# A change to a kernel

A Trainium2 kernel in raw Bass. Each change is traced through the code before it is run; then its result is given, and at the end why.

## The inputs

From the reference program:

~~~python
kernel_name = 'mk_decoder_preln_d2_seqx_r8_73dbb5'
~~~

The reference program's inputs, by name, type and shape:

~~~text
x: float32 [16, 56, 256]
ctx_2048: float32 [16, 1500, 256]
mask_BxSx4224_bf0: bool [16, 56, 528]
L0_attn_W_qkv: float32 [8192, 256]
L0_attn_W_z: float32 [4096, 256]
L0_attn_W_b: float32 [32, 256]
L0_attn_W_a: float32 [32, 256]
L0_attn_conv_w: float32 [8192, 4]
L0_attn_dt_bias: float32 [32]
L0_attn_A_log: float32 [32]
L0_attn_norm_w: float32 [128]
L0_attn_W_out: float32 [256, 4096]
L0_xattn_wq: float32 [256, 256]
L0_xattn_wk: float32 [256, 256]
L0_xattn_wv: float32 [256, 256]
L0_xattn_wo: float32 [256, 256]
L0_ffn_gate_w: float32 [8, 256]
L0_ffn_w1: float32 [8, 512, 256]
L0_ffn_w2: float32 [8, 256, 512]
L0_ffn_w3: float32 [8, 512, 256]
L1_attn_Wq: float32 [256, 256]
L1_attn_bq: float32 [256]
L1_attn_Wk: float32 [128, 256]
L1_attn_bk: float32 [128]
L1_attn_Wv: float32 [128, 256]
L1_attn_bv: float32 [128]
L1_attn_Wo: float32 [256, 256]
L1_attn_bo: float32 [256]
L1_attn_rand_matrix: float32 [8, 16]
L1_xattn_Wq: float32 [256, 2048]
L1_xattn_Wk: float32 [256, 512]
L1_xattn_Wv: float32 [256, 512]
L1_xattn_Wo: float32 [2048, 256]
L1_xattn_q_norm_w: float32 [128]
L1_xattn_k_norm_w: float32 [128]
L1_ffn_W_r: float32 [8, 256]
L1_ffn_b_r: float32 [8]
L1_ffn_W1: float32 [1024, 256]
L1_ffn_b1: float32 [1024]
L1_ffn_W2: float32 [256, 1024]
L1_ffn_b2: float32 [256]
L1_ffn_A1: float32 [8, 8, 256]
L1_ffn_B1: float32 [8, 1024, 8]
L1_ffn_A2: float32 [8, 8, 1024]
L1_ffn_B2: float32 [8, 256, 8]
~~~

## The kernel

This version passes the check below. Parts that the changes do not touch are left out, as marked.

~~~python
from collections import namedtuple
from contextlib import ExitStack
import numpy as np
import concourse.bass as bass
from concourse import mybir
F32 = mybir.dt.float32
F32R = mybir.dt.float32r
ALU = mybir.AluOpType
ACT = mybir.ActivationFunctionType
AX = mybir.AxisListType
BATCH, SEQ, HID = 16, 56, 256
PAIRS = BATCH // 2
PT = 2 * SEQ
# ... lines 14 to 18 left out
SPLIT_TERMS = ((0, 0), (0, 1), (1, 0))
# ... lines 20 to 24 left out
SYS = PAIRS * GV
UNITS = PAIRS * GV // 4
BLK = SEQ // 2
CTX, KT = 1500, 125
NKT = CTX // KT
KS = 500
# ... lines 31 to 37 left out
XH, XKV, XD = 16, 4, 128
XG = XH // XKV
GDN_BATCHES = 3
class Shared:
    pass
def sb(nc, ctx, name, shape, dt=F32):
    return ctx.enter_context(nc.sbuf_tensor(f"{name}_sb", list(shape), dt))
# ... lines 45 to 50 left out
def sems(nc, ctx, tag, names, pairs="", slots=""):
    ctx.callback(nc.all_engine_barrier)
    found = [sem(nc, ctx, f"{tag}_{n}") for n in names.split()]
    found += [[sem(nc, ctx, f"{tag}_{n}{j}") for j in range(2)] for n in pairs.split()]
    found += [[sem(nc, ctx, f"{tag}_{n}{j}") for j in range(ContextValues.SLOTS)] for n in slots.split()]
    return namedtuple("Semaphores", f"{names} {pairs} {slots}")(*found)
def load_constants(nc, k, t):
    with ExitStack() as ctx:
# ... lines 59 to 66 left out
        def _(pool):
            nc.gpsimd.memset(k.ones[:], 1.0).then_inc(s.filled, 1)
# ... lines 69 to 80 left out
def layernorm(nc, k, tag, loads, early=()):
    with ExitStack() as ctx:
# ... lines 83 to 88 left out
        s = sems(nc, ctx, tag, "loaded stats meanvar var_ready rstd_ready xn_ready turned copied")
# ... lines 90 to 98 left out
        def _(dve):
# ... lines 100 to 107 left out
            for p in range(PAIRS):
                nc.vector.tensor_scalar(xn[:, p, :], k.x[:, p, :], meanvar[:, p, 0:1], rstd[:, p:p + 1],
                                        ALU.subtract, ALU.mult).then_inc(s.xn_ready, 1)
            for b in (1, 3):
                dve.wait_ge(s.turned, b + 1)
                nc.vector.tensor_copy(k.xnT[:, b % CC, (b // CC) * HALF:(b // CC + 1) * HALF],
                                      ps[:, b, 0:HALF]).then_inc(s.copied, 1)
# ... lines 115 to 129 left out
        def _(act):
            for b in (0, 2):
                act.wait_ge(s.turned, b + 1)
                nc.scalar.copy(k.xnT[:, b % CC, (b // CC) * HALF:(b // CC + 1) * HALF],
                               ps[:, b, 0:HALF]).then_inc(s.copied, 1)
def overlap_view(tensor, base, count, width):
    first = tensor[:, base, 0:width]
# ... lines 137 to 194 left out
def gdn_project(nc, k, t, grp, s, ctx):
# ... lines 196 to 288 left out
    def _(dve):
# ... lines 290 to 314 left out
        def values(h, n, tiles):
            dve.wait_ge(s.roots, 2 * n + 2)
            for q in tiles:
                dve.wait_ge(s.v_turned[h % 2], 4 * (grp * 2 + h // 2) + q + 1)
                nc.vector.tensor_tensor(k.v[:, h * VPK + q // 2, (q % 2) * HPAIRS:(q % 2 + 1) * HPAIRS, :],
                                        psv[0:PT, q % 2, :].rearrange("q (p d) -> q p d", p=HPAIRS),
                                        nk[:, (q % 2) * HPAIRS:(q % 2 + 1) * HPAIRS].unsqueeze(2)
                                        .broadcast_to([PT, HPAIRS, 128]), ALU.mult).then_inc(s.v_done, 1)
# ... lines 323 to 350 left out
class ContextValues:
    SLOTS = 3
    def __init__(self, nc, k, t, s, ctx, tag, ps, batch, tiles_before):
        self.nc, self.k, self.t, self.s, self.ps = nc, k, t, s, ps
        self.batch, self.before = batch, tiles_before
# ... lines 356 to 360 left out
    def load(self, act, y):
        if y >= self.SLOTS:
            act.wait_ge(self.s.v_ps, self.before + 2 * (y - self.SLOTS + 1))
        src = self.t["c_ctxT"][self.batch + y // (NKT // 2)]
        lo = y % (NKT // 2) * 2 * KT
        act.dma_start(self.raw[:, y % self.SLOTS], src[:, :, lo:lo + 256]).then_inc(self.s.v_raw[y % self.SLOTS], 16)
    def product(self, pe, x, uses_before):
        y = x // 2
        slot = y % self.SLOTS
        if x % 2 == 0:
            pe.wait_ge(self.s.v_raw[slot], uses_before * 16 + 16 * (y // self.SLOTS + 1))
# ... lines 372 to 377 left out
    def evict(self, act, x, tiles):
# ... lines 379 to 381 left out
        self.nc.scalar.copy(self.stage[:, x % 2, :], self.ps[:, x % 2, :]).then_inc(self.s.v_staged, 1)
# ... lines 383 to 390 left out
def gdn_systems_and_solve(nc, k, t, grp, s, ctx):
# ... lines 392 to 405 left out
    TILES = GDN_BATCHES * NKT
# ... lines 407 to 438 left out
    def _(pool):
        with pool.Fori(0, PAIRS) as p:
            for j in range(2):
                pool.wait_ge(s.emm[j], grp * PAIRS + p)
                nc.gpsimd.tensor_tensor(urhs[:, j], k.upto[:].unsqueeze(1).broadcast_to([PT, 4, PT]),
                                        k.logdecay[:, p, bass.ds(grp * GV + j * 4, 4)].unsqueeze(2)
                                        .broadcast_to([PT, 4, PT]), ALU.mult).then_inc(s.u_ready[j], 1)
# ... lines 446 to 449 left out
        ones = k.ones[0:2 * SYS, 0:2 * BLK].rearrange("m (b r) -> m b r", b=2)
        nc.gpsimd.tensor_tensor(flat(tsys[:])[:, :, 0:BLK * BLK:BLK + 1], ones, ones, ALU.mult).then_inc(s.t_zero, 1)
# ... lines 452 to 495 left out
    def _(dve):
        nc.vector.memset(dec[0][:, :, 0:1], 1.0).then_inc(s.lead, 1)
        nc.vector.memset(dec[1][:, :, 0:1], 1.0).then_inc(s.lead, 1)
        nc.vector.tensor_tensor(cs[:].rearrange("q p (h e) -> q p h e", e=VPK),
                                k.beta[:, :, bass.ds(grp * GV, GV)].rearrange("q p (h e) -> q p h e", e=VPK),
                                k.rnk2[:].rearrange("q h p -> q p h").unsqueeze(3)
                                .broadcast_to([PT, PAIRS, GK, VPK]), ALU.mult).then_inc(s.lead, 1)
# ... lines 503 to 527 left out
def gdn_output(nc, k, t, grp, s, ctx):
# ... lines 529 to 554 left out
    def _(sp):
        sp.dma_start(wo[:], t["gdn_wo"][grp]).then_inc(s.wo_in, 16)
# ... lines 557 to 620 left out
    def _(act):
        for i in range(UNITS + 6):
            u = i
            if u < UNITS:
# ... lines 625 to 627 left out
                nc.scalar.copy(y[:, u % 3, :], ps[0:PT, Y[u % 2], :]).then_inc(s.y_ready, 1)
# ... lines 629 to 633 left out
            if u == 0:
                act.wait_ge(s.wo_in, 16 * grp + 16)
                nc.scalar.mul(wo[:], wo[:], k.normw[:]).then_inc(s.wo_scaled, 1)
            u = i - 5
            if 0 <= u < UNITS:
# ... lines 639 to 641 left out
                nc.scalar.copy(ogT[:, u % 2, :], ps[:, T, 0:4 * PT]).then_inc(s.ogT, 1)
    @block.vector
    def _(dve):
        nc.vector.tensor_copy(rq[:].rearrange("q p (h e) -> q p h e", e=VPK),
                              k.rnq[:].rearrange("q h p -> q p h").unsqueeze(3)
                              .broadcast_to([PT, PAIRS, GK, VPK])).then_inc(s.rq, 1)
# ... lines 648 to 650 left out
        for i in range(UNITS + 6):
            u = i
            if u < UNITS:
# ... lines 654 to 657 left out
                nc.vector.tensor_tensor(quad(d[:, u % 2, :]), k.v[:, q * 4:q * 4 + 4, p, :], quad(ps[0:PT, Y[u % 2], :]),
                                        ALU.subtract).then_inc(s.d_ready, 1)
# ... lines 660 to 707 left out
        k.after = sb(nc, ctx, "after", [PT, PT])
# ... lines 709 to 737 left out
def context_projections(nc, k, t):
    with ExitStack() as ctx:
# ... lines 740 to 748 left out
        def _(pool):
            nc.gpsimd.memset(k.qP[:, :, :, SEQ:], 0.0).then_inc(s.padded, 1)
# ... lines 751 to 770 left out
        def evacuate(eng, n, copy, scaled):
            eng.wait_ge(s.product, n + 1)
            done = (s.even, s.odd)[n % 2]
            if n < 4:
                f, half = n // 2, n % 2
                scaled(k.qP[:, f, half * PAIRS:(half + 1) * PAIRS, 0:SEQ],
                       ps[:, n, 0:HALF].rearrange("d (b n) -> d b n", n=SEQ), 1 / 16).then_inc(done, 1)
            elif n < 8:
                copy(k.knT[:, n // 2 % 2, n % 2 * HALF:(n % 2 + 1) * HALF], ps[:, n, 0:HALF]).then_inc(done, 1)
            else:
                copy(k.vnew[:, 2 * (n - 8):2 * (n - 8) + 2, :].rearrange("q b d -> q (b d)"),
                     ps[0:SEQ, n % 8, :]).then_inc(done, 1)
# ... lines 783 to 790 left out
def context_softmax(nc, k, t):
# ... lines 792 to 794 left out
    QT = 4
    LATER = PAIRS - 2
    with ExitStack() as ctx:
# ... lines 798 to 804 left out
        ps_s = pb(nc, ctx, "cs_ps_s", 4)
        ps_t = pb(nc, ctx, "cs_ps_t", 2)
        ps_o = pb(nc, ctx, "cs_ps_o", 1)
        ps_x = pb(nc, ctx, "cs_ps_x", 1)
        s = sems(nc, ctx, "cs", "scored negmax exped turned act_copied dve_copied rtotal pv o_ready o_turned oT_ready "
# ... lines 810 to 814 left out
        def _(sp):
            for p in range(2, PAIRS):
                loads = list(context_loads(k, t, p))
                sp.wait_ge(s.scored, p - 1)
# ... lines 819 to 824 left out
        def _(pe):
            def scores(p, spans):
# ... lines 827 to 835 left out
                if 3 in spans:
# ... lines 837 to 842 left out
                    last.then_inc(s.scored, 1)
# ... lines 844 to 893 left out
        def copy_probs(eng, copy, p, r, copied):
# ... lines 895 to 897 left out
            copy(pT[0:n, tiles[0]:tiles[-1] + 1, :].rearrange("q i n -> q (i n)"),
                 ps_t[0:n, r % 2, 0:len(tiles) * 128]).then_inc(copied, 1)
# ... lines 900 to 914 left out
        def _(dve):
            for i in range(PAIRS + 2):
# ... lines 917 to 930 left out
                if new is not None:
                    dve.wait_ge(s.scored, new + 1)
                    nc.vector.tensor_reduce(negmax[:, new % 2:new % 2 + 1], ps_s[:, :, 0:SPAN], AX.XY, ALU.max,
                                            negate=True).then_inc(s.negmax, 1)
                if old is not None:
# ... lines 936 to 940 left out
                    nc.vector.tensor_scalar_mul(o[:], ps_o[:, 0, 0:HID], rtotal[:, j:j + 1]).then_inc(s.o_ready, 1)
# ... lines 942 to 963 left out
def context_attention(nc, k, t):
    with ExitStack() as ctx:
# ... lines 966 to 971 left out
        k.ca = sems(nc, ctx, "ca", "", pairs="t_in n_in")
        context_projections(nc, k, t)
        context_softmax(nc, k, t)
def route(nc, k, tag, norm_tag, weight, bias, experts=8, loads=(), awaited=None,
          pool_work=None, act_work=None):
    N = PAIRS * experts
    with ExitStack() as ctx:
# ... lines 979 to 990 left out
        before = sb(nc, ctx, f"{tag}_before", [PT, N, experts])
# ... lines 992 to 1002 left out
        def _(sp):
            for dst, src, loaded in loads:
                sp.dma_start(dst, src).then_inc(loaded, 16)
            if awaited is not None:
# ... lines 1007 to 1024 left out
        def _(dve):
            count = [0]
            def wait_all():
                dve.wait_ge(s.chain, count[0])
            def step(ins):
# ... lines 1030 to 1061 left out
def expert_weights(nc, k):
    with ExitStack() as ctx:
# ... lines 1064 to 1069 left out
        def _(dve):
# ... lines 1071 to 1077 left out
            nc.vector.tensor_tensor(k.wfull[:], picked[:], rtotal[:].unsqueeze(2)
                                    .broadcast_to([PT, PAIRS, E0]), ALU.mult).then_inc(s.done, 1)
def swiglu_split(nc, k, s, pool, e, j, step):
# ... lines 1081 to 1085 left out
    if step % 2 == 0:
        nc.gpsimd.tensor_tensor(high, k.raw[:, cols], k.ones[:, 0:1].broadcast_to([128, high.shape[1]]),
                                ALU.mult).then_inc(s.split, 1)
    else:
        pool.wait_ge(s.split, SPLITS * e + step)
        nc.gpsimd.tensor_tensor(low, k.raw[:, cols], high, ALU.subtract).then_inc(s.split, 1)
def swiglu_experts(nc, k, t, s):
    FT = F0 // 128
    W13 = CC * F0
    with ExitStack() as ctx:
# ... lines 1096 to 1109 left out
        def _(sp):
            for e in range(1, E0):
                sp.wait_ge(s.split, SPLITS * e)
                sp.dma_start(k.raw[:], t["s_w"][e]).then_inc(s.raw_in, 16)
        @block.tensor
        def _(pe):
            with pe.Fori(0, E0 // 2) as i:
                for j in range(2):
                    e = i * 2 + j
                    pe.wait_ge(s.split, SPLITS * e + 2)
# ... lines 1120 to 1130 left out
                    pe.wait_ge(s.split, SPLITS * e + 4)
                    for p in range(PAIRS):
# ... lines 1133 to 1141 left out
                        last.then_inc(s.used[j], 1)
        @block.scalar
        def _(act):
            with act.Fori(0, E0 // 2) as i:
                for j in range(2):
                    e = i * 2 + j
                    for q in range(Q + 1):
# ... lines 1149 to 1153 left out
                        if q == 1:
                            act.wait_ge(s.used[j], PAIRS * i)
                        if q:
                            act.wait_ge(s.hidden, Q * e + q)
                            nc.scalar.copy(tile(hs[:, j, 0], q - 1), hid[:, (q - 1) % 2, :]).then_inc(s.high, 1)
        @block.vector
        def _(dve):
            with dve.Fori(0, E0 // 2) as i:
                for j in range(2):
                    e = i * 2 + j
                    for q in range(Q + 1):
# ... lines 1165 to 1170 left out
                        if q:
                            dve.wait_ge(s.high, Q * e + q)
                            nc.vector.tensor_tensor(tile(hs[:, j, 1], q - 1), hid[:, (q - 1) % 2, :],
                                                    tile(hs[:, j, 0], q - 1), ALU.subtract).then_inc(s.low, 1)
                    for p in range(PAIRS):
                        dve.wait_ge(s.used[j], PAIRS * i + p + 1)
# ... lines 1177 to 1180 left out
        def _(pool):
            def turn(i, last):
                for j in range(2):
                    e = i * 2 + j
                    if not (last and j == 1):
                        pool.wait_ge(s.used[1 - j], PAIRS * (i + j))
# ... lines 1187 to 1191 left out
def routed_swiglu(nc, k, t):
    with ExitStack() as ctx:
# ... lines 1194 to 1201 left out
        s = sems(nc, ctx, "sw", "raw_in split first_high x_split upped gated hidden high low added", pairs="used")
        W13 = 2 * CC * F0
        first = ((k.xs[:, 0], k.xs[:, 1], k.xnT[:]), (k.ws[:, 0, 0, 0:W13], k.ws[:, 0, 1, 0:W13], k.raw[:, 0:W13]),
                 (k.ws[:, 0, 0, W13:], k.ws[:, 0, 1, W13:], k.raw[:, W13:]))
        def high_parts(act):
            for high, low, src in first:
                if src is first[1][2]:
                    act.wait_ge(s.raw_in, 16)
                nc.scalar.copy(high, src).then_inc(s.first_high, 1)
        def low_parts(pool):
            for n, (high, low, src) in enumerate(first):
                pool.wait_ge(s.first_high, n + 1)
                done, by = (s.x_split, 1) if n == 0 else (s.split, 2)
                nc.gpsimd.tensor_tensor(low, src, high, ALU.subtract).then_inc(done, by)
# ... lines 1216 to 1220 left out
def feature_products(nc, k, t):
# ... lines 1222 to 1226 left out
    with ExitStack() as ctx:
# ... lines 1228 to 1249 left out
        s = sems(nc, ctx, "fp", "loaded product biased chain ssqm norm rnorm turned copied feat argued ready sined")
# ... lines 1251 to 1259 left out
        def _(pe):
# ... lines 1261 to 1270 left out
            for turn in range(PAIRS + 1):
                if turn < PAIRS:
                    if turn >= 2:
                        pe.wait_ge(s.copied, turn - 1)
# ... lines 1275 to 1282 left out
                pe.wait_ge(s.copied, p + 1)
# ... lines 1284 to 1290 left out
        def _(act):
# ... lines 1292 to 1297 left out
            for p in range(PAIRS):
# ... lines 1299 to 1301 left out
                nc.scalar.copy(rotT[:, p % 2, :], ps[:, p % 2, 0:3 * PT]).then_inc(s.copied, 1)
# ... lines 1303 to 1306 left out
        def _(dve):
            count = [0]
            def step(ins):
                ins.then_inc(s.chain, 1)
                count[0] += 1
                dve.wait_ge(s.chain, count[0])
# ... lines 1313 to 1326 left out
            step(nc.vector.tensor_tensor(sq[:], rot[:], rot[:], ALU.mult))
            step(nc.vector.tensor_reduce(ssq[:], sq[:], AX.X, ALU.add))
# ... lines 1329 to 1332 left out
            nc.vector.tensor_tensor(rotn[:], rot[:], rnorm[:].unsqueeze(2).broadcast_to([PT, NH, AD]), ALU.mult)\
# ... lines 1334 to 1341 left out
            step(nc.vector.tensor_scalar(near[:], arg[:], float(1 / (2 * np.pi)), MAGIC, ALU.mult, ALU.add))
            step(nc.vector.tensor_scalar(sq[:], near[:], -MAGIC, None, ALU.add))
            step(nc.vector.scalar_tensor_tensor(out=rot[:], in0=sq[:], scalar=-TWO_PI_HI, in1=arg[:],
                                                op0=ALU.mult, op1=ALU.add))
            step(nc.vector.scalar_tensor_tensor(out=crossed[:], in0=sq[:], scalar=-TWO_PI_LO, in1=rot[:],
                                                op0=ALU.mult, op1=ALU.add))
            nc.vector.tensor_scalar(near[:], crossed[:], PI, -PI, ALU.min, ALU.max).then_inc(s.ready, 1)
def feature_mix(nc, k, t):
    QN, KN = AH * AD, AHKV * AD
    with ExitStack() as ctx:
# ... lines 1352 to 1358 left out
        FIRST = GROUPS * GDN_BATCHES + 1
        TILES = (BATCH - FIRST) * NKT
        made = ContextValues(nc, k, t, k.fv, ctx, "fm", ps_v, FIRST, NKT)
        s = sems(nc, ctx, "fm", "prod scored prod2 mixed out back turned copied")
        block = ctx.enter_context(nc.Block())
        @block.gpsimd
        def _(pool):
            for p in range(PAIRS):
                if p >= 2:
                    pool.wait_ge(s.scored, p - 1)
                feat = k.feat[:, p * QKH:(p + 1) * QKH, :]
                nc.gpsimd.tensor_tensor(prod[:, p % 2], feat[:, 0:AH, :].unsqueeze(2)
                                        .broadcast_to([PT, AH, AHKV, AD]),
                                        feat[:, AH:, :].unsqueeze(1).broadcast_to([PT, AH, AHKV, AD]),
                                        ALU.mult).then_inc(s.prod, 1)
        @block.vector
        def _(dve):
            for p in range(PAIRS):
                dve.wait_ge(s.prod, p + 1)
                nc.vector.tensor_reduce(score[:, p % 2], prod[:, p % 2], AX.X, ALU.add).then_inc(s.scored, 1)
                dve.wait_ge(s.scored, p + 1)
                dve.wait_ge(s.mixed, p)
                nc.vector.tensor_tensor(prod2[:], score[:, p % 2].unsqueeze(2).broadcast_to([PT, AH, AD, AHKV]),
                                        k.vals[:, p, :].rearrange("q (h d) -> q d h", d=AD).unsqueeze(1)
                                        .broadcast_to([PT, AH, AD, AHKV]), ALU.mult).then_inc(s.prod2, 1)
# ... lines 1384 to 1386 left out
        def _(sp):
            made.load_weights(sp)
            for p in range(PAIRS):
                sp.wait_ge(s.mixed, p + 1)
                for e in range(2):
                    sp.dma_start(k.scratch_f[2 * p + e].rearrange("h t d -> t h d"),
                                 mixed[e * SEQ:(e + 1) * SEQ, p]).then_inc(s.out, 16)
# ... lines 1394 to 1397 left out
        def _(pe):
            pe.wait_ge(k.fv.v_w, 32)
            for x in range(TILES):
                made.product(pe, x, NKT // 2 // made.SLOTS)
# ... lines 1402 to 1409 left out
        def _(act):
            for y in range(made.SLOTS):
                made.load(act, y)
            for x in range(TILES):
                made.evict(act, x, TILES)
            made.finish(act, TILES)
            for b in range(4):
                act.wait_ge(s.turned, b + 1)
                nc.scalar.mul(k.oT[:, b % CC, (b // CC) * HALF:(b // CC + 1) * HALF], ps[:, b, 0:HALF],
                              2.0 / AD).then_inc(s.copied, 1)
def feature_attention(nc, k, t):
    with ExitStack() as ctx:
# ... lines 1422 to 1426 left out
        k.scratch_f = nc.dram_tensor("scratch_f", [BATCH, AH, SEQ, AD], F32, kind="Internal").ap()
        k.fv = sems(nc, ctx, "fv", "v_w v_ps v_staged", pairs="v_out", slots="v_raw")
# ... lines 1429 to 1431 left out
def split_piece(nc, k, pool, pre, n, slot):
    pool.wait_ge(pre.raw_in, 16 * n + 16)
    nc.gpsimd.tensor_tensor(k.piece[:, slot, 0], k.raw[:], k.ones[:, 0:1].unsqueeze(2)
                            .broadcast_to([128, CC, KS]), ALU.mult).then_inc(pre.split, 1)
    pool.wait_ge(pre.split, 2 * n + 1)
    nc.gpsimd.tensor_tensor(k.piece[:, slot, 1], k.raw[:], k.piece[:, slot, 0], ALU.subtract)\
        .then_inc(pre.split, 1)
def grouped_queries(nc, k, t, pre):
    QUADS = PAIRS * XKV
    with ExitStack() as ctx:
        w = sb(nc, ctx, "gq_w", [128, CC, XH * XD])
        nw = sb(nc, ctx, "gq_nw", [128, 2])
        wraw = sb(nc, ctx, "gq_wraw", [128, CC, XKV * XD])
# ... lines 1445 to 1450 left out
        qT = sb(nc, ctx, "gq_qT", [128, 2, 2, XH, SEQ])
# ... lines 1452 to 1454 left out
        s = sems(nc, ctx, "gq", "product squared ssq mean rms normed turned weight copied")
# ... lines 1456 to 1459 left out
        def _(sp):
            sp.dma_start(k.raw[:], t["x_ctxT"][0]).then_inc(pre.raw_in, 16)
            sp.dma_start(wraw[:], t["x_wk"]).then_inc(pre.w_in, 16)
            sp.wait_ge(pre.split, 2)
            sp.dma_start(k.raw[:], t["x_ctxT"][1]).then_inc(pre.raw_in, 16)
            for p in range(PAIRS):
                sp.wait_ge(s.copied, XKV * (p + 1))
                sp.dma_start(k.scratch_q[p], qT[:, p % 2]).then_inc(out[p % 2], 16)
# ... lines 1468 to 1470 left out
        def _(pe):
            for u in range(QUADS + 2):
                if u < QUADS:
                    p, g = u // XKV, u % XKV
# ... lines 1475 to 1481 left out
                if v >= 0:
                    pe.wait_ge(s.normed, v + 1)
                    if v >= 2:
                        pe.wait_ge(s.copied, v - 1)
# ... lines 1486 to 1490 left out
        def _(act):
            act.wait_ge(s.weight, 1)
            for u in range(QUADS + 2):
                if u == QUADS // 4:
                    act.wait_ge(pre.w_in, 16)
                    nc.scalar.copy(k.wk_split[:, 0], wraw[:]).then_inc(pre.w_high, 1)
# ... lines 1497 to 1502 left out
                if v >= 0:
                    p, g = v // XKV, v % XKV
# ... lines 1505 to 1507 left out
                    nc.scalar.mul(qT[:, p % 2, :, g * 4:(g + 1) * 4, :].rearrange("d j h n -> d h j n"),
                                  pt[:, v % 2, 0:4 * PT].rearrange("d (h j n) -> d h j n", h=4, j=2), nws[:]).then_inc(s.copied, 1)
        @block.gpsimd
        def _(pool):
            split_piece(nc, k, pool, pre, 0, 0)
            for u in range(QUADS):
                if u == QUADS // 2:
                    split_piece(nc, k, pool, pre, 1, 1)
                pool.wait_ge(s.mean, u + 1)
                if u >= 2:
                    pool.wait_ge(s.normed, u - 1)
                nc.gpsimd.tensor_tensor(rms[:, u % 2, :], mean[:, u % 2, :], k.minus_half[0:PT, 0:4], ALU.pow)\
                    .then_inc(s.rms, 1)
        @block.vector
        def _(dve):
            nc.vector.scalar_tensor_tensor(out=nws[:], in0=nw[:, 0:1], scalar=float(XD) ** -0.5, in1=nw[:, 1:2],
                                           op0=ALU.mult, op1=ALU.mult).then_inc(s.weight, 1)
            for u in range(QUADS):
                if u == QUADS // 2:
                    dve.wait_ge(pre.w_high, 1)
                    nc.vector.tensor_tensor(k.wk_split[:, 1], wraw[:], k.wk_split[:, 0], ALU.subtract).then_inc(pre.w_split, 1)
                dve.wait_ge(s.squared, u + 1)
                if u >= 2:
                    dve.wait_ge(s.mean, u - 1)
                nc.vector.tensor_reduce(ssq[:, u % 2, :], quad(sq[:]), AX.X, ALU.add).then_inc(s.ssq, 1)
                dve.wait_ge(s.ssq, u + 1)
                if u >= 2:
                    dve.wait_ge(s.rms, u - 1)
                nc.vector.tensor_scalar(mean[:, u % 2, :], ssq[:, u % 2, :], 1.0 / XD, 1e-6, ALU.mult, ALU.add)\
                    .then_inc(s.mean, 1)
                dve.wait_ge(s.rms, u + 1)
                if u >= 2:
                    dve.wait_ge(s.turned, u - 1)
                nc.vector.tensor_tensor(quad(qn[:, u % 2, :]), quad(ps[0:PT, u % 4, :]),
                                        rms[:, u % 2, :].unsqueeze(2).broadcast_to([PT, 4, 128]), ALU.mult)\
# ... lines 1543 to 1549 stand in the diff
    PIECES = NKT // QT
    ROUNDS = NKT // QT
    with ExitStack() as ctx:
# ... lines 1553 to 1560 stand in the diff
        kmean = sb(nc, ctx, "gx_kmean", [KT, 2, 4])
        krms = sb(nc, ctx, "gx_krms", [KT, 2, 4])
        kn = sb(nc, ctx, "gx_kn", [KT, 2, 512])
        prob = sb(nc, ctx, "gx_prob", [PT, 2, CTX])
        pT = sb(nc, ctx, "gx_pT", [KT, NKT, 2, PT])
        negmax = sb(nc, ctx, "gx_negmax", [PT, 2])
        total = sb(nc, ctx, "gx_total", [PT, 2])
        rtotal = sb(nc, ctx, "gx_rtotal", [PT, 2])
        ps_s = pb(nc, ctx, "gx_ps_s", 3)
        ps_t = pb(nc, ctx, "gx_ps_t", 2)
# ... lines 1571 to 1577 stand in the diff
        quad = lambda x: x.rearrange("q (v n) -> q v n", v=4)
        TURNS = 2 * NKT + 2 * HP * ROUNDS
        LACKING = ((ROUNDS + 1) // 2, ROUNDS // 2)
        def plan(first, last):
            tasks, n = [], 0
            def turn(kind, e, x):
                nonlocal n
                tasks.append((kind, e, x, n % 2, n // 2))
                n += 1
            def so_far():
                return (n + 1) // 2, n // 2
            if first:
                n = ROUNDS
            for e in range(2 * HP):
                j, h = e // HP % 2, e % HP
                making = not (last and j == 1)
                made = list(range(FIRST[h - 1], FIRST[h])) if making and h else []
# ... lines 1595 to 1601 stand in the diff
                tasks.append(("exp", e, 0, None, None))
                for tile in made:
                    tasks.append(("scale_keys", e, tile, None, None))
                for tile in made:
                    if tile % QT == QT - 1 and not (last and tile // QT > 0):
                        tasks.append(("split", e, tile // QT, None, None))
                if e % 2 and (e > 1 or not first):
                    tasks.append(("late_values", e - 3, 0, 0, copies))
# ... lines 1610 to 1615 stand in the diff
                    turn("turn_keys", e, tile)
                for tile in tiles:
                    tasks.append(("make_keys", e, tile, None, None))
# ... lines 1619 to 1624 stand in the diff
        def ending():
            tasks = [("turn_probs", -1, r, r % 2, r // 2) for r in range(ROUNDS)]
            uses = ((ROUNDS + 1) // 2, ROUNDS // 2)
            return tasks + [("early_values", -2, 0, (ROUNDS - 1) % 2, uses),
                            ("late_values", -2, 0, (ROUNDS - 1) % 2, uses), ("project", -1, 0, None, None)]
        def pairs(eng, task):
            def run(i, tasks, lacking=LACKING):
                before = [TURNS // 2 * i + (NKT // 2 - x) for x in lacking]
                for kind, e, n, bank, uses in tasks:
                    if isinstance(uses, tuple):
                        uses = [before[b] + uses[b] for b in range(2)]
                    elif uses is not None:
                        uses = before[bank] + uses
                    task(i, kind, e, n, bank, uses)
            run(0, plan(True, False))
            with eng.Fori(0, PAIRS - 2) as i:
# ... lines 1641 to 1646 stand in the diff
            j = e // HP
            return (j + 1) % 2, NKT * (2 * i + j + 1) + tile
        @block.sync
        def _(sp):
# ... lines 1651 to 1679 stand in the diff
            pair(PAIRS - 1, False, True)
        @block.tensor
        def _(pe):
            def make_keys(slot, count, tile, pieces, fresh=False):
                if tile % QT == 0:
                    pe.wait_ge(pre.split, 2 * pieces)
                if not fresh:
                    pe.wait_ge(s.k_normed, count - 1)
                lo = tile % QT * KT
                terms = [(c, a, b) for c in range(CC) for a, b in SPLIT_TERMS]
                for c, a, b in terms:
                    last = nc.tensor.matmul(ps_k[0:KT, tile % 2, :], piece[:, slot, a, c, lo:lo + KT], wk[:, b, c, :],
                                            start=((c, a, b) == terms[0]), stop=((c, a, b) == terms[-1]))
                last.then_inc(s.k_ps, 1)
            def turn_keys(tile, count, bank, use):
                pe.wait_ge(s.k_normed, count + 1)
                pe.wait_ge(copied[bank], use)
                for g in range(XKV):
                    last = nc.tensor.transpose(ps_t[:, bank, g * KT:(g + 1) * KT],
                                               kn[:, tile % 2, g * 128:(g + 1) * 128], k.ident[0:KT, 0:KT])
                last.then_inc(turned[bank], 1)
            def task(i, kind, e, n, bank, use):
                j, h = e // HP % 2, e % HP
# ... lines 1703 to 1715 stand in the diff
                    turn_keys(n, count, bank, use)
                elif kind == "make_keys":
                    slot, count = key_tile(i, e, n)
                    pn = PIECES * (j + 1) + n // QT
                    make_keys(pn % 2, count, n, 2 * PIECES * i + pn + 1)
                elif kind == "turn_probs":
                    if n == 0:
                        pe.wait_ge(s.probn, step + 1)
                    pe.wait_ge(copied[bank], use)
                    for x in range(QT):
                        last = nc.tensor.transpose(ps_t[0:KT, bank, x * PT:(x + 1) * PT],
                                                   prob[:, e % 2, (n * QT + x) * KT:(n * QT + x + 1) * KT],
                                                   k.ident[0:PT, 0:PT])
                    last.then_inc(turned[bank], 1)
                elif kind in ("early_values", "late_values"):
                    early = kind == "early_values"
                    if early:
# ... lines 1733 to 1744 stand in the diff
                elif kind == "project":
                    pe.wait_ge(s.wo_in, 16)
                    pe.wait_ge(s.stored, HP * i)
                    for x in range(XH):
                        last = nc.tensor.matmul(ps_o[0:PT, 0, 0:HID], oT[:, x, :], wo[:, x, :],
                                                start=(x == 0), stop=(x == XH - 1))
                    last.then_inc(s.projected, 1)
            for tile in range(NKT):
                make_keys(tile // QT % 2, tile, tile, tile // QT + 1, tile < 2)
                if tile:
                    turn_keys(tile - 1, tile - 1, (tile - 1) % 2, (tile - 1) // 2)
            turn_keys(NKT - 1, NKT - 1, (NKT - 1) % 2, (NKT - 1) // 2)
            pairs(pe, task)
        def copy_keys(eng, copy, slot, tile, bank, use):
            eng.wait_ge(turned[bank], use + 1)
            copy(kT[:, slot, :, tile * KT:(tile + 1) * KT],
                 ps_t[:, bank, 0:XKV * KT].rearrange("d (g n) -> d g n", g=XKV)).then_inc(copied[bank], 1)
        def copy_probs(eng, copy, e, r, bank, use):
            eng.wait_ge(turned[bank], use + 1)
            copy(pT[:, r * QT:(r + 1) * QT, e % 2, :], ps_t[0:KT, bank, 0:QT * PT].rearrange("q (x n) -> q x n", n=PT))\
                .then_inc(copied[bank], 1)
        @block.scalar
        def _(act):
            def square(count, tile, fresh=False):
                act.wait_ge(s.k_ps, count + 1)
                if not fresh:
                    act.wait_ge(s.k_ssq, count - 1)
                nc.scalar.square(ksq[:, tile % 2], ps_k[0:KT, tile % 2, :]).then_inc(s.k_sq, 1)
            def task(i, kind, e, n, bank, use):
                j, h = e // HP % 2, e % HP
                step = 2 * HP * i + e
                if kind == "exp":
                    act.wait_ge(s.negmax, step + 1)
                    nc.scalar.activation(prob[:, e % 2, :].rearrange("q (b n) -> q b n", b=NKS), ps_s[0:PT, :, 0:KS],
                                         ACT.Exp, bias=negmax[:, e % 2:e % 2 + 1],
# ... lines 1780 to 1785 stand in the diff
                    copy_probs(act, nc.scalar.copy, e, n, bank, use)
                elif kind == "late_values":
                    act.wait_ge(s.pv, HP * i + e // 2 + 1)
                    if e == 0:
# ... lines 1790 to 1799 stand in the diff
            def root(count, tile):
                pool.wait_ge(s.k_mean, count + 1)
                nc.gpsimd.tensor_tensor(krms[:, tile % 2], kmean[:, tile % 2], k.minus_half[0:KT, 0:4], ALU.pow)\
                    .then_inc(s.k_rms, 1)
# ... lines 1804 to 1818 stand in the diff
            def sum_keys(count, tile):
                dve.wait_ge(s.k_sq, count + 1)
                nc.vector.tensor_reduce(kssq[:, tile % 2], quad(ksq[:, tile % 2]), AX.X, ALU.add).then_inc(s.k_ssq, 1)
                dve.wait_ge(s.k_ssq, count + 1)
                nc.vector.tensor_scalar(kmean[:, tile % 2], kssq[:, tile % 2], 1.0 / XD, 1e-6, ALU.mult, ALU.add)\
                    .then_inc(s.k_mean, 1)
            def scale_keys(count, tile):
                dve.wait_ge(s.k_rms, count + 1)
                nc.vector.tensor_tensor(quad(kn[:, tile % 2, :]), quad(ps_k[0:KT, tile % 2, :]),
                                        krms[:, tile % 2].unsqueeze(2).broadcast_to([KT, 4, 128]), ALU.mult)\
                    .then_inc(s.k_normed, 1)
            def task(i, kind, e, n, bank, use):
                j, h = e // HP % 2, e % HP
                step = 2 * HP * i + e
                if kind == "scores":
                    dve.wait_ge(s.scored, step + 1)
                    nc.vector.tensor_reduce(negmax[:, e % 2:e % 2 + 1], ps_s[0:PT, :, 0:KS], AX.XY, ALU.max,
                                            negate=True).then_inc(s.negmax, 1)
                elif kind == "sum_keys":
                    sum_keys(key_tile(i, e, n)[1], n)
                elif kind == "scale_keys":
                    scale_keys(key_tile(i, e, n)[1], n)
                elif kind == "norm":
                    dve.wait_ge(s.exped, step + 1)
                    nc.vector.reciprocal(rtotal[:, e % 2:e % 2 + 1], total[:, e % 2:e % 2 + 1]).then_inc(s.rtotal, 1)
                    dve.wait_ge(s.rtotal, step + 1)
                    nc.vector.tensor_scalar_mul(prob[:, e % 2, :], prob[:, e % 2, :],
                                                rtotal[:, e % 2:e % 2 + 1]).then_inc(s.probn, 1)
                elif kind == "turn_probs" and dve_copies(n):
                    copy_probs(dve, nc.vector.tensor_copy, e, n, bank, use)
                elif kind == "project":
                    dve.wait_ge(s.projected, i)
                    nc.vector.tensor_tensor(k.x[:, i - 1, :], k.x[:, i - 1, :], ps_o[0:PT, 0, 0:HID], ALU.add)\
                        .then_inc(s.added, 1)
            for tile in range(NKT):
# ... lines 1854 to 1857 left out
            copy_keys(dve, nc.vector.tensor_copy, 0, NKT - 1, 1, (NKT - 1) // 2)
            pairs(dve, task)
def grouped_attention(nc, k, t):
    k.scratch_q = nc.dram_tensor("scratch_q", [PAIRS, 128, 2, XH, SEQ], F32, kind="Internal").ap()
    with ExitStack() as ctx:
        k.wk_split = sb(nc, ctx, "ga_wk", [128, 2, CC, XKV * XD], F32R)
        k.raw = sb(nc, ctx, "ga_raw", [128, CC, KS])
        k.piece = sb(nc, ctx, "ga_piece", [128, 2, 2, CC, KS], F32R)
        pre = sems(nc, ctx, "ga", "raw_in split w_in w_high w_split")
        grouped_queries(nc, k, t, pre)
        grouped_softmax(nc, k, t, pre)
def lora_slots(nc, k, a1):
    ER = E1 * R1
    with ExitStack() as ctx:
# ... lines 1872 to 1875 left out
        s = sems(nc, ctx, "ls", "product onehot chosen weight scaled zeroed masked turned copied low summed")
# ... lines 1877 to 1896 left out
        def _(act):
            for n in range(4):
                act.wait_ge(s.turned, n + 1)
                nc.scalar.copy(k.zs[:, 0, n // 2, (n % 2) * HALF:(n % 2 + 1) * HALF], pt[:, n, 0:HALF])\
                    .then_inc(s.copied, 1)
        @block.vector
        def _(dve):
# ... lines 1904 to 1914 left out
            for m in range(2):
                for p in range(PAIRS):
                    nc.vector.scalar_tensor_tensor(out=z[:, m, p, 0:ER].rearrange("q (e r) -> q e r", r=R1),
                                                   in0=psv[:, p, :].rearrange("q (e r) -> q e r", r=R1), scalar=LSCALE,
                                                   in1=k.onehot[:, m, p, :].unsqueeze(2).broadcast_to([PT, E1, R1]),
                                                   op0=ALU.mult, op1=ALU.mult).then_inc(s.masked, 1)
            dve.wait_ge(s.masked, 2 * PAIRS)
            nc.vector.tensor_tensor(z[:, 1, :, 0:ER], z[:, 1, :, 0:ER], z[:, 0, :, 0:ER], ALU.subtract)\
                .then_inc(s.masked, 1)
            for n in range(4):
                dve.wait_ge(s.copied, n + 1)
                cols = slice((n % 2) * HALF, (n % 2 + 1) * HALF)
                nc.vector.tensor_tensor(k.zs[:, 1, n // 2, cols], pt[:, n, 0:HALF], k.zs[:, 0, n // 2, cols],
                                        ALU.subtract).then_inc(s.low, 1)
def lora_mlp(nc, k, w1s, b1xs, b1, w2a2, b2x, b2):
    FT = F1 // 128
    ER = E1 * R1
    with ExitStack() as ctx:
# ... lines 1933 to 1939 left out
        s = sems(nc, ctx, "lm", "upped differed based changed first_gelued gelued downed weighed parted zeroed summed turned copied last added")
# ... lines 1941 to 1948 left out
        def _(pe):
            for n in range(N):
# ... lines 1951 to 1954 left out
                terms = [(w1s[:, a, c, f * 128:(f + 1) * 128], k.xs[:, b, c, cols])
                         for c in range(CC) for a, b in SPLIT_TERMS]
                terms += [(b1xs[:, a, f * 128:(f + 1) * 128], k.zs[:, b, 0, cols]) for a, b in SPLIT_TERMS]
                for x, (weight, values) in enumerate(terms):
# ... lines 1959 to 1963 left out
                for x, (a, b) in enumerate(SPLIT_TERMS):
                    last = nc.tensor.matmul(up[:, 2 + n % 2, 0:HALF], b1xs[:, a, f * 128:(f + 1) * 128],
                                            k.zs[:, b, 1, cols], start=(x == 0), stop=(x == len(SPLIT_TERMS) - 1))
# ... lines 1967 to 1983 left out
            for p in range(PAIRS):
                pe.wait_ge(s.copied, p // HPAIRS + 1)
# ... lines 1986 to 1990 left out
        def _(act):
# ... lines 1992 to 2002 left out
            for half in range(2):
                act.wait_ge(s.turned, half + 1)
                nc.scalar.copy(z2T[:, half * HALF:(half + 1) * HALF], pt[:, half, 0:HALF]).then_inc(s.copied, 1)
        @block.vector
        def _(dve):
# ... lines 2008 to 2022 left out
            for n in range(2 * PAIRS):
# ... lines 2024 to 2031 left out
                nc.vector.tensor_tensor(part[:, m, :].rearrange("q (e r) -> q e r", r=R1),
                                        down[0:PT, m, HID:HID + ER].rearrange("q (e r) -> q e r", r=R1),
                                        k.onehotw[:, m, p, :].unsqueeze(2).broadcast_to([PT, E1, R1]), ALU.mult)\
# ... lines 2035 to 2043 left out
def routed_lora(nc, k, t):
    with ExitStack() as ctx:
# ... lines 2046 to 2068 left out
        def high_parts(act):
            for parts, src in to_split:
                if src is w1:
                    act.wait_ge(s.loaded, 16 * len(operands))
                nc.scalar.copy(parts[:, 0], src[:]).then_inc(s.high, 1)
        def low_parts(pool):
            for n, (parts, src) in enumerate(to_split):
                pool.wait_ge(s.high, n + 1)
                nc.gpsimd.tensor_tensor(parts[:, 1], src[:], parts[:, 0], ALU.subtract).then_inc(s.low, 1)
# ... lines 2078 to 2083 left out
def decoder(nc, t, out, stages=range(6)):
    with ExitStack() as ctx:
# ... lines 2086 to 2089 left out
        k.ones = sb(nc, ctx, "ones", [128, 128])
# ... lines 2091 to 2093 left out
        k.values_hbm = nc.dram_tensor("values_hbm", [BATCH, 128, NKT, XKV * XD], F32, kind="Internal").ap()
# ... lines 2095 to 2185 left out
~~~

## The check

Each version is built for the chip and then run in the instruction-level simulator with its race detector on. The run must end, and the outputs must be finite and agree with the reference within bounds. A version can fail by a data race, a semaphore race, a deadlock, NaN or inf, wrong values, a read of memory that it has not written, or a refusal by the build. The simulator fills memory that was never written with NaN and refuses most reads of bytes that still belong to an earlier tile.

## Change 1, to the kernel above

~~~diff
--- before.py
+++ after.py
@@ -1543,7 +1543,7 @@
                     .then_inc(s.normed, 1)
 def grouped_softmax(nc, k, t, pre):
     HP = XH // 2
-    TILES = [2, 2, 1, 2, 2, 2, 1, 0]
+    TILES = [2, 2, 2, 2, 2, 2, 0, 0]
     FIRST = [sum(TILES[:h]) for h in range(HP + 1)]
     QT = 4
     PV = 2 * QT
@@ -1553,8 +1553,10 @@
         wo = sb(nc, ctx, "gx_wo", [128, XH, HID])
         wk, piece = k.wk_split, k.piece
         kT = sb(nc, ctx, "gx_kT", [128, 2, XKV, CTX])
-        val = sb(nc, ctx, "gx_val", [128, 2, NKT, XKV * XD])
-        qT = sb(nc, ctx, "gx_qT", [128, 2, XH, SEQ])
+        khalf = sb(nc, ctx, "gx_khalf", [128, 2, 2, CTX], F32R)
+        val = sb(nc, ctx, "gx_val", [128, 2, NKT, XD])
+        qraw = sb(nc, ctx, "gx_qraw", [128, XH, SEQ])
+        qhalf = sb(nc, ctx, "gx_qhalf", [128, 2, 2, XH, SEQ], F32R)
         oT = sb(nc, ctx, "gx_oT", [128, XH, PT])
         ksq = sb(nc, ctx, "gx_ksq", [KT, 2, 512])
         kssq = sb(nc, ctx, "gx_kssq", [KT, 2, 4])
@@ -1571,7 +1573,7 @@
         ps_k = pb(nc, ctx, "gx_ps_k", 2)
         ps_o = pb(nc, ctx, "gx_ps_o", 1)
         s = sems(nc, ctx, "gx", "scored negmax exped rtotal probn pv stored projected added "
-                 "k_ps k_sq k_ssq k_mean k_rms k_normed wo_in", pairs="q_in val_in")
+                 "k_ps k_sq k_ssq k_mean k_rms k_normed wo_in q_in q_high q_split k_high k_low", pairs="val_in")
         turned = [sem(nc, ctx, f"gx_turned{j}") for j in range(2)]
         copied = [sem(nc, ctx, f"gx_copied{j}") for j in range(2)]
         block = ctx.enter_context(nc.Block())
@@ -1595,7 +1597,7 @@
                 tiles = list(range(FIRST[h], FIRST[h + 1])) if making else []
                 old = e or not first
                 copies = so_far()
-                tasks.append(("scores", e, 0, None, copies))
+                tasks.append(("scores", e, 0, None, None))
                 if old:
                     for r in range(ROUNDS - 1):
                         turn("turn_probs", e - 1, r)
@@ -1610,6 +1612,10 @@
                 if old:
                     turn("turn_probs", e - 1, ROUNDS - 1)
                 tasks.append(("norm", e, 0, None, None))
+                if h == HP - 1 and not (last and j == 1):
+                    tasks.append(("halve_keys", e, 0, None, so_far()))
+                if h == HP // 2 + 1 and not (last and j == 1):
+                    tasks.append(("halve_queries", e, 0, None, None))
                 if e % 2 == 0 and old:
                     tasks.append(("early_values", e - 2, 0, (n - 1) % 2, so_far()))
                 for tile in made:
@@ -1619,6 +1625,8 @@
                     tasks.append(("square_keys", e, tile, None, None))
                 for tile in tiles:
                     tasks.append(("sum_keys", e, tile, None, None))
+                if h % 2 == 0 and h < HP - 2:
+                    tasks.append(("halve_keys", e, h // 2 + 1, None, None))
                 if e == 1 and not first:
                     tasks.append(("project", -1, 0, None, None))
             return tasks
@@ -1641,6 +1649,9 @@
                 run(i + 1, plan(False, False))
             run(PAIRS - 1, plan(False, True))
             run(PAIRS, ending(), [x + NKT // 2 for x in LACKING])
+        def slab(i, e, group):
+            following = group == 0
+            return (e // HP + following) % 2, 2 * XKV * i + XKV * (e // HP + following) + group
         def dve_copies(r):
             return r == ROUNDS - 1
         def key_tile(i, e, tile):
@@ -1651,29 +1662,34 @@
             def load(n):
                 sp.wait_ge(pre.split, 2 * n)
                 sp.dma_start(k.raw[:], t["x_ctxT"][n]).then_inc(pre.raw_in, 16)
-            def load_q(i, j, used):
-                if used is not None:
-                    sp.wait_ge(s.scored, used)
-                sp.dma_start(qT[:, j], k.scratch_q[i, :, j]).then_inc(s.q_in[j], 16)
-            def load_values(batch, slot, used):
+            def load_values(batch, group, used):
                 if used is not None:
                     sp.wait_ge(s.pv, used)
-                sp.dma_start(val[:, slot], k.values_hbm[batch]).then_inc(s.val_in[slot], 16)
+                sp.dma_start(val[:, group % 2], k.values_hbm[batch][:, :, group * XD:(group + 1) * XD])\
+                    .then_inc(s.val_in[group % 2], 16)
+            def load_queries(i, j, split):
+                if split is not None:
+                    sp.wait_ge(s.q_split, split)
+                sp.dma_start(qraw[:], k.scratch_q[i, :, j]).then_inc(s.q_in, 16)
             load(2)
-            load_q(0, 0, None)
+            load_queries(0, 0, None)
             load_values(0, 0, None)
             sp.dma_start(wo[:], t["x_wo"]).then_inc(s.wo_in, 16)
             for n in range(3, PIECES + 2):
                 load(n)
+            load_queries(0, 1, 1)
             def pair(i, first, last):
-                load_q(i, 1, None if first else 2 * HP * i)
-                for q in range(PIECES + 2, PIECES + 3 if last else 3 * PIECES + 2):
-                    load(2 * PIECES * i + q)
-                    if q == PIECES + 2:
-                        load_values(i * 2 + 1, 1, None if first else HP * i)
-                    if q == 2 * PIECES + 2:
-                        load_q(i + 1, 0, 2 * HP * i + HP)
-                        load_values(i * 2 + 2, 0, HP * i + HP // 2)
+                for j in range(2):
+                    for g in range(1, XKV + 1):
+                        batch, group = i * 2 + j + g // XKV, g % XKV
+                        if last and j == 1 and group == 0:
+                            continue
+                        load_values(batch, group, None if first and j == 0 and g == 1 else HP * i + XKV * j + g - 1)
+                        q = (j + 1) * PIECES + g + 1
+                        if g < XKV and not (last and (j == 1 or g > 1)):
+                            load(2 * PIECES * i + q)
+                        if g == 2 and not last:
+                            load_queries(i + 1, j, 2 * i + j + 2)
             pair(0, True, False)
             with sp.Fori(0, PAIRS - 2) as i:
                 pair(i + 1, False, False)
@@ -1703,13 +1719,15 @@
                 step = 2 * HP * i + e
                 if kind == "scores":
                     if h == 0:
-                        pe.wait_ge(s.q_in[j], 16 * i + 16)
-                        for b in range(2):
-                            pe.wait_ge(copied[b], use[b])
+                        pe.wait_ge(s.q_split, 2 * i + j + 1)
+                    if h % 2 == 0:
+                        pe.wait_ge(s.k_low, HP * i + e // 2 + 1)
                     pe.wait_ge(s.exped, step)
                     for b in range(NKS):
-                        last = nc.tensor.matmul(ps_s[0:PT, b, 0:KS], qT[:, j, 2 * h:2 * h + 2, :],
-                                                kT[:, j, h // 2, b * KS:(b + 1) * KS], start=True, stop=True)
+                        for x, (of_q, of_k) in enumerate(SPLIT_TERMS):
+                            last = nc.tensor.matmul(ps_s[0:PT, b, 0:KS], qhalf[:, j, of_q, 2 * h:2 * h + 2, :],
+                                                    khalf[:, h // 2 % 2, of_k, b * KS:(b + 1) * KS],
+                                                    start=(x == 0), stop=(x == len(SPLIT_TERMS) - 1))
                     last.then_inc(s.scored, 1)
                 elif kind == "turn_keys":
                     slot, count = key_tile(i, e, n)
@@ -1733,12 +1751,11 @@
                         pe.wait_ge(s.stored, HP * i + e // 2)
                         if e == 0:
                             pe.wait_ge(s.added, i)
-                        if h == 0:
-                            pe.wait_ge(s.val_in[j], 16 * i + 16)
+                        pe.wait_ge(s.val_in[h // 2 % 2], 64 * i + 32 * (e // HP) + h // 4 * 16 + 16)
                     pe.wait_ge(copied[bank], use[bank] - 1 if early else use[bank])
                     pe.wait_ge(copied[1 - bank], use[1 - bank])
                     for x in range(0, PV) if early else range(PV, NKT):
-                        last = nc.tensor.matmul(ps_o[:, 0, 0:2 * PT], val[0:KT, j, x, h // 2 * 128:(h // 2 + 1) * 128],
+                        last = nc.tensor.matmul(ps_o[:, 0, 0:2 * PT], val[0:KT, h // 2 % 2, x, :],
                                                 pT[:, x], start=(x == 0), stop=(x == NKT - 1))
                     if not early:
                         last.then_inc(s.pv, 1)
@@ -1780,6 +1797,8 @@
                                          accum_out=total[:, e % 2:e % 2 + 1]).then_inc(s.exped, 1)
                 elif kind == "square_keys":
                     square(key_tile(i, e, n)[1], n)
+                elif kind == "halve_keys":
+                    high_keys(*slab(i, e, n), n, step, use)
                 elif kind == "turn_keys":
                     copy_keys(act, nc.scalar.copy, key_tile(i, e, n)[0], n, bank, use)
                 elif kind == "turn_probs" and not dve_copies(n):
@@ -1790,10 +1809,18 @@
                         act.wait_ge(s.projected, i)
                     nc.scalar.copy(oT[:, 2 * h:2 * h + 4, j * SEQ:(j + 1) * SEQ],
                                    ps_o[:, 0, 0:2 * PT].rearrange("d (h n) -> d h n", h=4)).then_inc(s.stored, 1)
+            def high_keys(slot, count, group, step, copies):
+                if copies is not None:
+                    for b in range(2):
+                        act.wait_ge(copied[b], copies[b])
+                if step is not None and not (isinstance(step, int) and step < 2):
+                    act.wait_ge(s.scored, step - (group == 0))
+                nc.scalar.copy(khalf[:, group % 2, 0], kT[:, slot, group]).then_inc(s.k_high, 1)
             for tile in range(NKT):
                 square(tile, tile, tile < 2)
                 if tile and (tile - 1) % 2 == 0:
                     copy_keys(act, nc.scalar.copy, 0, tile - 1, 0, (tile - 1) // 2)
+            high_keys(0, 0, 0, None, (NKT // 2, NKT // 2))
             pairs(act, task)
         @block.gpsimd
         def _(pool):
@@ -1804,15 +1831,35 @@
             def task(i, kind, e, n, bank, use):
                 if kind == "scale_keys":
                     root(key_tile(i, e, n)[1], n)
+                elif kind == "halve_keys":
+                    low_keys(*slab(i, e, n), n)
+                elif kind == "halve_queries":
+                    j = e // HP
+                    halve_queries(2 * i + j + 1, 1 - j, HP * (2 * i + j))
                 elif kind == "split":
                     split(2 * PIECES * i + PIECES * (e // HP + 1) + n + 2, (e // HP + 1 + n) % 2)
             def split(n, slot):
                 pool.wait_ge(s.k_ps, QT * (n - 1))
                 split_piece(nc, k, pool, pre, n, slot)
+            def low_keys(slot, count, group):
+                pool.wait_ge(s.k_high, count + 1)
+                nc.gpsimd.tensor_tensor(khalf[:, group % 2, 1], kT[:, slot, group], khalf[:, group % 2, 0],
+                                        ALU.subtract).then_inc(s.k_low, 1)
+            def halve_queries(batch, slot, used):
+                pool.wait_ge(s.q_in, 16 * batch + 16)
+                if not (isinstance(used, int) and used == 0):
+                    pool.wait_ge(s.scored, used)
+                nc.gpsimd.tensor_tensor(qhalf[:, slot, 0], qraw[:], k.ones[:, 0:1].unsqueeze(2)
+                                        .broadcast_to([128, XH, SEQ]), ALU.mult).then_inc(s.q_high, 1)
+                pool.wait_ge(s.q_high, batch + 1)
+                nc.gpsimd.tensor_tensor(qhalf[:, slot, 1], qraw[:], qhalf[:, slot, 0], ALU.subtract)\
+                    .then_inc(s.q_split, 1)
+            halve_queries(0, 0, 0)
             for tile in range(NKT):
                 root(tile, tile)
                 if tile % QT == QT - 1:
                     split(tile // QT + 2, tile // QT % 2)
+            low_keys(0, 0, 0)
             pairs(pool, task)
         @block.vector
         def _(dve):
~~~

### Trace

1. Hunks in order.
   - `TILES` becomes [2,2,2,2,2,2,0,0].
   - SBUF: `khalf` (F32R), `qraw` and `qhalf` (F32R) are added, `val` is narrowed to `XD` columns, and `qT` is gone.
   - Semaphores: `q_in` becomes single; `q_high`, `q_split`, `k_high` and `k_low` are added; `val_in` stays a pair.
   - Plan: "scores" loses `copies`; "halve_keys" (h=7, and h=0,2,4) and "halve_queries" (h=5) are added.
   - `slab` is added.
   - SP: values load per group, queries go into `qraw`, and the raw loads are re-interleaved.
   - PE: scores run three split matmuls, and values use `val[.., h//2%2, ..]`.
   - ACT gains `high_keys`; pool gains `low_keys` and `halve_queries`.

2. Space. Removed per partition: `val` 49152 and `qT` 7168, together 56320. Added: 24000 + 12288 + 3584 + 14336 = 54208. The total shrinks and PSUM is unchanged. Semaphores grow by three.

3. `TILES` sums to 12, so FIRST = 0,2,4,6,8,10,12,12,12. Tiles 10,11 are made at h=5, and scaled and turned at h=6. At h=7 `made` is empty, so the next batch's slab is complete before "halve_keys" at h=7. Turns per pair are still 48+24=72. With `first`, n starts at 3 and `before`=[4,5], so `so_far()` (2,1) gives 6,6, matching the prologue's `(NKT//2, NKT//2)`.

4. Do piece splits still fit? Split tasks fall at tiles 3,7,11, which is h=2,4,6. `split` waits `k_ps` at `QT*(n-1)`: piece 5 needs 16 (12 plus four tiles from h=0,1), piece 6 at e=4 needs 20 (h=2,3), and piece 7 at e=6 needs 24 (h=4,5). All come from earlier PE steps. `make_keys` of tile 8 at h=4 needs piece 5, split at e=2. In j=1, tile 0 needs piece 6 (e=4), tile 4 piece 7 (e=6), tile 8 piece 8 (e=10). Each closes.

5. `slab` counts: e=0,n=1 gives slot 0, count 1. e=7,n=0 gives slot 1, count 4. e=8,n=1 gives slot 1, count 5. e=15,n=0 gives slot 0, count 8. The prologue is count 0. PE waits `k_low >= HP*i + e//2 + 1`: 1 at e=0, 2 at e=2, 5 at e=8, 8 at e=14, then 9 at the next pair's e=0. The increments match one for one.

6. Can ACT overwrite `khalf` while PE reads it? Group 2 at h=2 writes half 0, last used by steps 0,1, and waits `scored >= 2`. Group 3 at h=4 writes half 1, used by 2,3, and waits 4. Group 0 at h=7 writes half 0, used by 4,5, and waits 7-1=6. At e=8 group 1 waits 8, covering steps 6,7. The only skipped wait is e=0 of the first pair, where half 1 is fresh. Pool writes the low half after `k_high`, so it inherits the wait.

7. `kT` accesses. Prologue columns come from both ACT and DVE; `high_keys(0, 0, 0, None, ...)` waits both `copied` at 6, and pool follows through `k_high`. In the loop, the h=7 copy waits both `copied` counts. Refilling a slab starts at h=1 of the next batch; its last reader is pool's group 3 at h=4 of the batch before. Scores at h=6 waited for that `k_low`, and ACT's exp waits `negmax`, which waits `scored`. The removed `copied` waits on PE at h=0 guarded `kT`, which PE no longer reads.

8. Queries. `load_queries(0,0,None)` gives `q_in` 16, and pool's prologue splits it, so `q_split`=1. `load_queries(0,1,1)` follows. At (i,j,h=5), batch 2i+j+1 is split into slot 1-j after `scored >= 8(2i+j)`, when the prior batch in that slot is finished. The reload waits `q_split >= 2i+j+2`, after both reads of `qraw`. PE waits `2i+j+1`. Last: batch 15 is loaded in pair 6, j=1, after `q_split` 15, and split at pair 7, e=5. Only one load is in flight on `q_in`, so the Trainium skill's warning about two DMAs sharing one semaphore is not met.

9. Values. Slot `group % 2` is reloaded at `pv >= HP*i+4j+g-1`: g=2 waits 1 (group 0 used), g=3 waits 2, g=4 waits 3, j=1 g=1 waits 4. PE's wait: e=0 slot 0 at 16; e=2 slot 1 at 16; e=4 slot 0 at 32; e=8 slot 0 at 48. For e=-2: h=6, slot 1, 64i-32+16+16=64i, exactly four earlier slot-1 loads. The source slice is [128,12,128], equal to the destination.

10. Does SP's new order deadlock? SP: values g1, raw 5; values g2 (`pv` 1, at PE e=3), raw 6 (split of 5, pool e=2), queries (`q_split` 2, pool e=5); values g3 (`pv` 2, PE e=5), raw 7. Pool needs raw 5 at e=2, 6 at e=4, 7 at e=6, each available in time. PE scores at e=6 need pool's e=4 halving, which needs raw 6, which needs PE e=3. At e=8 they need pool e=7, past raw 7, needing PE e=5. For j=1, raw 8 follows `pv` 4 (PE e=9) for pool e=10; raw 9 follows `pv` 5 (e=11) for e=12; raw 10 follows `q_split` 3 (e=13) and `pv` 6 (e=13) for e=14. The next raw 11 follows `pv` 8 at PE e=1, for pool e=2. Last pair: only raw 47 loads, as before. No cycle.

11. ACT at e=7 waits for DVE's round-2 copy of e-1, which precedes DVE's norm and needs only PE's transpose. In the prologue, pool's query split precedes `root` and needs `load(2)`, whose `pre.split >= 4` was met in `grouped_queries`. That closes.

12. Operands. F32R halves are produced by `nc.scalar.copy` and by pool multiply and subtract, legal SBUF operands for both engines. Pool touches no PSUM. Matmul operands are both F32R, stationary 112 columns, moving 500, inside one bank. `start`/`stop` bracket three terms per bank; the order (q,k) high-high, high-low, low-high keeps accuracy. The group index is `h // 2`, halved at the matching slot.

13. `step - (group == 0)` subtracts a bool from a loop expression; a bool is an int in Python, so a small builder doubt at most. `slab`, `high_keys`, `low_keys` and `halve_queries` are all defined before they are called.

14. Forecast: no fault stands. The riskiest new access is ACT's refill of `khalf[:, 0]` at h=7, closed by `act.wait_ge(self-count)` in the form `s.scored, step - (group == 0)`. The SP ordering is the next risk and was closed by step 10. A pass is expected.

Verdict before the run: it passes the check (chance of passing: 85 in 100).

### Result

The version passed the check. It also gave the right result on a Trainium2 chip.

## Why change 1 passed

A near version deadlocked:

~~~text
DeadlockException: Deadlock detected!
simulate(): machine quiescent with 8 timeline(s) still parked — deadlock:
  Core 0: PE waits for SP, SP waits for PE.
  The program has branches, so an instruction said to be still to come may never run.
  Core 0: PE is stuck at I-10443 (EventSemaphore, just before kernel.py:1758): gx_val_in1 (Sem127) is 64 and must be >= 128. SP I-9213 (DMACopy, kernel.py:1668) would add 16, but comes 1 instruction after I-16160, where SP is stuck; 7 more instructions would add to it.
[cut]
~~~

From that version to this one:

~~~diff
--- before.py
+++ after.py
@@ -1752,5 +1752,5 @@
                         if e == 0:
                             pe.wait_ge(s.added, i)
-                        pe.wait_ge(s.val_in[h // 2 % 2], 64 * i + 32 * j + h // 4 * 16 + 16)
+                        pe.wait_ge(s.val_in[h // 2 % 2], 64 * i + 32 * (e // HP) + h // 4 * 16 + 16)
                     pe.wait_ge(copied[bank], use[bank] - 1 if early else use[bank])
                     pe.wait_ge(copied[1 - bank], use[1 - bank])
@@ -1815,5 +1815,5 @@
                         act.wait_ge(copied[b], copies[b])
                 if step is not None and not (isinstance(step, int) and step < 2):
-                    act.wait_ge(s.scored, step - 1 + (group == 0))
+                    act.wait_ge(s.scored, step - (group == 0))
                 nc.scalar.copy(khalf[:, group % 2, 0], kT[:, slot, group]).then_inc(s.k_high, 1)
             for tile in range(NKT):
~~~

The easiest place to break is the PE's value wait for the tail of the previous pair. `plan` issues `("early_values", e - 2, ...)` at e=0, so e is -2 there, and `j, h = e // HP % 2, e % HP` gives j=1 and h=6. The passing line uses `32 * (e // HP)`, which is -32. At i=1 it waits for 64 - 32 + 16 + 16 = 64. Slot 1 has had four loads in pair 0 (g=1 and 3 for each j), which is exactly 64.

The near version used `32 * j`, which is +32, so it waited for 128. The message shows this: `gx_val_in1` "is 64 and must be >= 128". SP's next value load needs `s.pv` at 8, and that eighth increment comes from the late values of the same e=-2, behind the PE's blocked wait. That closes the PE and SP cycle. The deciding rule comes from the code: the index taken modulo 2 loses the sign of a task from the previous pair.

The changed ACT wait does not bear on that deadlock. ACT's exp of the same step already waited for `s.negmax` at `step + 1`, and DVE raised it only after `s.scored` reached `step + 1`.

The trace in hindsight. The forecast was right. Step 9 decided it: it put e=-2 into the printed wait and got 64i, the exact point where the near version fails. Step 10 adds the SP order that makes such an error a cycle.

Step 9 is loose: "exactly four earlier slot-1 loads" holds at i=1 only; 64i is 4i loads. Step 14 quotes `act.wait_ge(self-count)`, which is not in the code; the line is `act.wait_ge(s.scored, step - (group == 0))`. Step 6 calls the e=0 wait of the first pair the only skipped one, but the prologue's `high_keys(0, 0, 0, None, ...)` skips the `scored` wait too, harmlessly, since no scores have run by then. Step 14 also ranks that refill riskiest, though the `negmax` wait of the preceding exp already orders it.

The result settles step 13's doubt about subtracting a bool. Step 11 relied in part on prologue order, which is printed.

To carry over. When a software-pipelined task carries a negative step for the previous iteration, evaluate every semaphore threshold at that step, keeping the signed quotient apart from the slot index taken modulo 2, and compare it with the increments issued by then.
